# A change to a kernel

A Trainium2 kernel in Tile. Each change is traced through the code before it is run; then its result is given, and at the end why.

## The inputs

From the reference program:

~~~python
kernel_name = 'mk_gps_d2_gnn_r8_40cd40'
~~~

The reference program's inputs, by name, type and shape:

~~~text
x: float32 [1250, 512]
src: int32 [40000]
dst: int32 [40000]
edge_attr_8: float32 [40000, 8]
L0_gnn_Wq: float32 [512, 512]
L0_gnn_bq: float32 [512]
L0_gnn_Wk: float32 [512, 512]
L0_gnn_bk: float32 [512]
L0_gnn_Wv: float32 [512, 512]
L0_gnn_bv: float32 [512]
L0_gnn_Wo: float32 [512, 512]
L0_gnn_bo: float32 [512]
L0_gnn_ln_att_g: float32 [512]
L0_gnn_ln_att_b: float32 [512]
L0_gnn_ln_ff_g: float32 [512]
L0_gnn_ln_ff_b: float32 [512]
L0_gnn_W1: float32 [1024, 512]
L0_gnn_b1: float32 [1024]
L0_gnn_W2: float32 [512, 1024]
L0_gnn_b2: float32 [512]
L0_mix_Wq: float32 [512, 8, 64]
L0_mix_bq: float32 [8, 64]
L0_mix_Wk: float32 [512, 8, 64]
L0_mix_bk: float32 [8, 64]
L0_mix_Wv: float32 [512, 8, 64]
L0_mix_bv: float32 [8, 64]
L0_mix_Wo: float32 [8, 64, 512]
L0_mix_bo: float32 [512]
L0_mix_ln1_scale: float32 [512]
L0_mix_ln1_bias: float32 [512]
L0_mix_W1: float32 [512, 256]
L0_mix_b1: float32 [256]
L0_mix_W2: float32 [256, 512]
L0_mix_b2: float32 [512]
L0_mix_ln2_scale: float32 [512]
L0_mix_ln2_bias: float32 [512]
L0_ffn_ln_g: float32 [512]
L0_ffn_ln_b: float32 [512]
L0_ffn_Wq: float32 [512, 512]
L0_ffn_Wk: float32 [512, 512]
L0_ffn_Wv: float32 [512, 512]
L0_ffn_Wo: float32 [512, 512]
L0_ffn_qn_g: float32 [64]
L0_ffn_kn_g: float32 [64]
L0_ffn_gate_W: float32 [512, 8]
L0_ffn_gate_b: float32 [8]
L0_ffn_W1: float32 [8, 512, 256]
L0_ffn_b1: float32 [8, 256]
L0_ffn_W2: float32 [8, 256, 512]
L0_ffn_b2: float32 [8, 512]
L1_gnn_W_gcn: float32 [512, 512]
L1_gnn_b_gcn: float32 [512]
L1_gnn_W_dense: float32 [512, 512]
L1_gnn_b_dense: float32 [512]
L1_mix_w_qkv: float32 [1536, 512]
L1_mix_w_proj: float32 [512, 512]
L1_mix_b_proj: float32 [512]
L1_mix_w_q: float32 [8, 64]
L1_mix_w_k: float32 [8, 64]
L1_ffn_w_q: float32 [512, 512]
L1_ffn_keys: float32 [8, 256, 2, 32]
L1_ffn_weight_down_embed: float32 [8192, 512]
L1_ffn_weight_up_embed: float32 [8192, 512]
~~~

## The kernel

This version passes the check below. Parts that the changes do not touch are left out, as marked.

~~~python
import math
from contextlib import ExitStack
import numpy as np
import concourse.bass as bass
import concourse.tile as tile
from concourse import mybir
from concourse.masks import make_identity
from concourse._compat import with_exitstack
F32 = mybir.dt.float32
BF16 = mybir.dt.bfloat16
I32 = mybir.dt.int32
U32 = mybir.dt.uint32
AF = mybir.ActivationFunctionType
OP = mybir.AluOpType
AX = mybir.AxisListType
PSUM = bass.MemoryType.PSUM
DRAM = bass.MemoryType.DRAM
SYNC = mybir.DependencyInfo(mybir.DependencyClass.Sync, mybir.DependencyReason.DATA)
P = 128
N = 1250
NP = 1280
NT = NP // P
TAIL = N - (NT - 1) * P
C = 512
KC = C // P
H = 8
D = C // H
E = 40000
EF = E // P
EC = EF + 1
EREM = E - EF * P
B = 3
G = 2 * B
W3 = 3 * (H + 1)
CH = H + 1
NKEY = NP * NP
NB = -(-EC // B)
NROW = NKEY + (G + 1) * P
BIG = 1.0e30
LOWEST = -3.0e38
WSHIFT = 40.0
CHUNKS = ((0, 512), (512, 512), (1024, 256))
GROUPS = ((0, 4), (4, 4), (8, 2))
NEXP = 8
TOPK = 16
NKEYS = 256
# ... lines 47 to 51 left out
):
    COLS[_name] = (sum(n for _, n in COLS.values()), _n)
NCOL = sum(n for _, n in COLS.values())
# ... lines 55 to 58 left out
def tile_gps_layers(ctx: ExitStack, tc: tile.TileContext, a, out):
    nc = tc.nc
    const = ctx.enter_context(tc.tile_pool(name="const", bufs=1))
    s_psum = ctx.enter_context(ExitStack())
    psum = s_psum.enter_context(tc.tile_pool(name="psum", bufs=1, space=PSUM))
    dram = ctx.enter_context(tc.tile_pool(name="dram", bufs=1, space=DRAM))
    def ps_mm(shape=(P, 512), name="mm"):
        return psum.tile(list(shape), F32, tag="mm", bufs=3, name=name)
    def ps_pairs(name):
        return psum.tile([P, B, W3], F32, tag=name, bufs=2 if name == "even" else 1, name=name)
    def ps_tr(shape=(P, 512), name="tr"):
        return psum.tile(list(shape), F32, tag="tr", bufs=2, name=name)
    ident = const.tile([P, P], F32, name="ident")
    make_identity(nc, ident)
# ... lines 73 to 75 left out
    nc.gpsimd.iota(diff, pattern=[[1, P]], base=0, channel_multiplier=-1,
                   allow_small_or_imprecise_dtypes=True)
    tri_t = const.tile([P, P], F32, name="tri_t")
    nc.vector.tensor_scalar(tri_t, diff, 0.0, None, op0=OP.is_ge)
    identb = const.tile([P, P], BF16, name="identb")
    nc.vector.tensor_copy(identb, ident)
    onesb = const.tile([P, P], BF16, name="onesb")
    nc.vector.memset(onesb, 1.0)
    cspread = const.tile([P, 2, P], F32, name="cspread")
    nc.vector.memset(cspread, 0.0)
    for i in range(2):
        for e in range(2):
            r = 64 * i + 32 * e
            nc.vector.memset(cspread[r:r + 1, i, e * D:(e + 1) * D], 1.0)
    cmask = const.tile([P, P], F32, name="cmask")
    nc.vector.tensor_scalar(cmask, diff, 0.0, -BIG, op0=OP.is_gt, op1=OP.mult)
# ... lines 92 to 101 left out
    def load_w(pool, name, kc, n, tag="w", bufs=None, eng=nc.sync):
        t = pool.tile([P, kc, n], F32, tag=tag, name=name, bufs=bufs)
        eng.dma_start(t, a[name].rearrange("(c p) o -> p c o", p=P))
        return t
    def rsqrt(pool, v, shape, eps, name, tag="rs"):
        w = pool.tile(shape, F32, tag=tag + "w", name=name + "w")
        nc.vector.tensor_scalar_add(w, v, eps)
        s = pool.tile(shape, F32, tag=tag + "s", name=name + "s")
        nc.scalar.activation(s, w, AF.Sqrt)
        r = pool.tile(shape, F32, tag=tag + "r", name=name + "r")
        nc.vector.reciprocal(r, s)
        nc.vector.tensor_mul(s, r, r)
        nc.vector.tensor_mul(s, s, w)
        nc.vector.tensor_scalar(s, s, -0.5, 1.5, op0=OP.mult, op1=OP.add)
        nc.vector.tensor_mul(r, r, s)
        return r
    def norm_stats(pool, x_t, eps, name):
        st = pool.tile([P, 6], F32, tag="ln_st", name=name + "st")
        nc.vector.bn_stats(st, x_t)
        mv = pool.tile([P, 2], F32, tag="ln_mv", name=name + "mv")
        nc.vector.bn_aggr(mv, st)
        return mv[:, 0:1], rsqrt(pool, mv[:, 1:2], [P, 1], eps, name)
    def norm(pool, dst, x_t, eps, name):
        m, r = norm_stats(pool, x_t, eps, name)
        nc.vector.tensor_scalar(dst, x_t, m, r, op0=OP.subtract, op1=OP.mult)
    def norm_affine(pool, dst, x_t, eps, g, b, name):
        m, r = norm_stats(pool, x_t, eps, name)
        nc.vector.scalar_tensor_tensor(dst, x_t, m, g, op0=OP.subtract, op1=OP.mult)
        nc.vector.scalar_tensor_tensor(dst, dst, r, b, op0=OP.mult, op1=OP.add)
    def transposed(dst, tiles, t, gain=None, shift=None):
        ps = ps_tr((P, KC, P))
        for c in range(KC):
            nc.tensor.transpose(ps[:, c, :], tiles[:, c * P:(c + 1) * P], ident)
        to = dst[:, :, t * P:(t + 1) * P]
        if gain is None:
            nc.any.tensor_copy(to, ps)
        else:
            for c in range(KC):
                nc.vector.tensor_scalar(to[:, c, :], ps[:, c, :], col(gain, c), col(shift, c),
                                        op0=OP.mult, op1=OP.add)
    def mm(ps, pairs):
        for i, (l, r) in enumerate(pairs):
            nc.tensor.matmul(ps, lhsT=l, rhs=r, start=i == 0, stop=i == len(pairs) - 1)
    def node_mm(ps, xT, t, w, n0=0, n1=C):
        mm(ps, [(xT[:, c, t * P:(t + 1) * P], w[:, c, n0:n1]) for c in range(xT.shape[1])])
    def chan_mm(ps, w, m, xT, c0, cn):
        mm(ps, [(w[:, c, m * P:(m + 1) * P], xT[:, c, c0:c0 + cn]) for c in range(xT.shape[1])])
    adj = dram.tile([NROW, CH], F32, name="adj")
    key_d = dram.tile([EC, P], F32, name="key_d")
    cnt_d = dram.tile([NP, NP], F32, name="cnt_d")
# ... lines 152 to 158 stand in the diff
    s_edge = ctx.enter_context(ExitStack())
    pe = s_edge.enter_context(tc.tile_pool(name="edge", bufs=1, side="right"))
    s_tmp = ctx.enter_context(ExitStack())
    ptmp = s_tmp.enter_context(tc.tile_pool(name="edgetmp", bufs=1, side="right"))
    zrow = pe.tile([P, 1800], F32, name="zrow")
    nc.gpsimd.memset(zrow, 0.0)
    adj_p = adj[0:NKEY, :].rearrange("(p r) c -> p (r c)", p=P)
    step = 16 * 1800
    for z0 in range(0, NKEY * CH // P, step):
        nc.sync.dma_start(adj_p[:, z0:z0 + step].rearrange("p (a f) -> p a f", f=1800),
                            zrow[:, None, :].to_broadcast([P, 16, 1800]))
    nc.sync.dma_start(adj[NKEY:NROW, :].rearrange("(p r) c -> p (r c)", p=P), zrow[:, :(G + 1) * CH])
    def edge_column(name, src, width, dt, fill):
        t = ptmp.tile([P, EC, width] if width > 1 else [P, EC], dt, name=name)
        nc.vector.memset(t[:, EF], fill) if width > 1 else nc.vector.memset(t[:, EF:EC], fill)
        nc.scalar.dma_start(t[:, :EF], src[0:EF * P].rearrange(
            "(p j) k -> p j k" if width > 1 else "(p j) -> p j", j=EF))
        tail = src[EF * P:E]
        nc.scalar.dma_start(t[:EREM, EF] if width > 1 else t[:EREM, EF:EC],
                          tail if width > 1 else tail[:, None])
        return t
    src_i = edge_column("src_i", a["src"], 1, I32, 0)
    dst_i = edge_column("dst_i", a["dst"], 1, I32, 0)
    wgt = edge_column("wgt", a["edge_attr_8"], H, F32, -BIG)
    spare_i = pe.tile([P, G + 1], I32, name="spare_i")
    nc.gpsimd.iota(spare_i, pattern=[[P, G + 1]], base=NKEY, channel_multiplier=1)
# ... lines 185 to 196 stand in the diff
                            spare[:, None, :G].to_broadcast([P, EC // G, G]), op=OP.subtract)
    if whole < EC:
        nc.vector.tensor_tensor(keyrel[:, whole:], key[:, whole:], spare[:, :EC - whole], op=OP.subtract)
    for c0 in range(0, EC, P):
        cn = min(P, EC - c0)
        ps = ps_tr((P, P))
        nc.tensor.transpose(ps[:cn, :], key[:, c0:c0 + cn], ident)
        kt = ptmp.tile([P, P], F32, tag="kt", name="kt", bufs=2)
        nc.vector.tensor_copy(kt[:cn], ps[:cn, :])
        nc.scalar.dma_start(key_d[c0:c0 + cn, :], kt[:cn])
    mx = pe.tile([P, H], F32, name="mx")
    nc.vector.tensor_reduce(mx, wgt.rearrange("p j h -> p h j"), axis=AX.X, op=OP.max)
    ps = ps_tr((P, P))
    nc.tensor.transpose(ps[:H, :], mx, ident)
    mxt = pe.tile([H, 1], F32, name="mxt")
    nc.vector.tensor_reduce(mxt, ps[:H, :], axis=AX.X, op=OP.max)
    ps = ps_tr((P, P))
    nc.tensor.matmul(ps[:, :H], lhsT=mxt[:, 0:1].to_broadcast([H, P]), rhs=ident[:H, :H],
                     start=True, stop=True)
    nc.vector.tensor_scalar(mx, ps[:, :H], -1.0, WSHIFT, op0=OP.mult, op1=OP.add)
    nc.vector.tensor_tensor(wgt, wgt, mx[:, None, :].to_broadcast([P, EC, H]), op=OP.add)
    nc.scalar.activation(wgt, wgt, AF.Exp)
    w3 = pe.tile([P, EC, W3], BF16, name="w3")
    nc.gpsimd.memset(w3, 0.0)
    nc.gpsimd.memset(w3[:, :, H:H + 1], 1.0)
    for i in range(3):
        part = w3[:, :, i * CH:i * CH + H]
        nc.vector.tensor_copy(part, wgt)
        if i < 2:
            nc.vector.tensor_tensor(wgt, wgt, part, op=OP.subtract)
    upto = pe.tile([P, B, P], BF16, name="upto")
    nc.vector.memset(upto, 1.0)
    nc.vector.tensor_scalar(upto[:, B - 1, :], diff, 0.0, None, op0=OP.is_le)
    s_tmp.close()
    pew = s_edge.enter_context(tc.tile_pool(name="edgew", bufs=2, side="right"))
    scattered = []
    def scatter_edges():
        def load_keys(c0):
            cn = min(G + B, EC - c0)
            kr = pew.tile([P, (G + B) * P], F32, name="kr")
# ... lines 237 to 240 left out
        def add_pairs(acc, eq, n, weights, start):
            for k in range(n):
                nc.tensor.matmul(acc[:, k, :], lhsT=eq[:, k * P:(k + 1) * P], rhs=weights,
                                 start=start and k == 0, stop=True, skip_group_check=True)
        def own(acc, kr, k0, c0, g, cnt, fresh):
            for c in range(g):
                n = (c + 1) * P
                eq = pew.tile([P, B * P], BF16, name="eq", bufs=3)
                nc.vector.scalar_tensor_tensor(
                    eq[:, :n], kr[:, k0 * P:k0 * P + n], key[:, c0 + c:c0 + c + 1],
                    upto[:, B - 1 - c:, :].rearrange("p c x -> p (c x)"), op0=OP.is_equal, op1=OP.mult,
                    accum_out=cnt[:, c:c + 1])
                add_pairs(acc, eq, c + 1, w3[:, c0 + c, :], fresh and c == 0)
        def across(acc, kr, k0, n, c0, g, weights, cnt, fresh):
            for c in range(g):
                eq = pew.tile([P, B * P], BF16, name="eqx", bufs=3)
                nc.vector.tensor_scalar(eq[:, :n * P], kr[:, k0 * P:(k0 + n) * P],
                                        key[:, c0 + c:c0 + c + 1], None, op0=OP.is_equal, op1=OP.add,
                                        accum_out=cnt[:, c:c + 1])
                add_pairs(acc, eq, n, weights(c), fresh and c == 0)
        def scatter(acc, cnt, c0, g, place):
            tot = pew.tile([P, B, CH], F32, name="tot", bufs=NB)
            nc.vector.tensor_reduce(tot[:, :g], acc[:, :g].rearrange("p c (t n) -> p c n t", t=3),
                                    axis=AX.X, op=OP.add)
            row = pew.tile([P, B], F32, name="row")
            nc.vector.scalar_tensor_tensor(row[:, :g], cnt[:, :g], 1.0, keyrel[:, c0:c0 + g],
                                           op0=OP.is_equal, op1=OP.mult)
            idx = pew.tile([P, B], I32, name="idx", bufs=NB)
            nc.vector.tensor_tensor(idx[:, :g], row[:, :g], spare[:, place:place + g], op=OP.add)
            near, cur = (scattered[-1] if scattered else []), []
            for c in range(g):
                st = nc.gpsimd.indirect_dma_start(
                    out=adj, out_offset=bass.IndirectOffsetOnAxis(ap=idx[:, c:c + 1], axis=0),
                    in_=tot[:, c, :], in_offset=None, compute_op=OP.add)
                for x in cur + near:
                    tc.declare_no_dep(st.ins, x.ins, reason="rows of a batch and of the one next to it differ")
                for x in (scattered[-2] if len(scattered) > 1 else []):
                    tc.add_manual_dep(st.ins, x.ins.name, SYNC, reason="rows of batches may agree")
                cur.append(st)
            scattered.append(cur)
        even = None
        for c0 in range(0, EC, G):
            g = min(B, EC - c0)
            o0 = c0 + g
            og = min(B, EC - o0)
            n0 = o0 + og
            ng = min(B, EC - n0)
            kr = load_keys(c0)
            acc = even or ps_pairs("even")
            cnt = pew.tile([P, B], F32, name="cnte")
            own(acc, kr, 0, c0, g, cnt, even is None)
# ... lines 292 to 294 left out
            scatter(acc, cnt, c0, g, 0)
            even = None
            if og:
                odd = ps_pairs("odd")
                own(odd, kr, g, o0, og, cnts[:, 1], True)
                if ng:
                    wx = pew.tile([P, B, W3], BF16, name="wx")
                    nc.vector.scalar_tensor_tensor(
                        wx[:, :og], cnts[:, 0, :og, None].to_broadcast([P, og, W3]), 0.0,
                        w3[:, o0:o0 + og, :], op0=OP.is_equal, op1=OP.mult)
                    even = ps_pairs("even")
                    across(even, kr, g + og, ng, o0, og, lambda c: wx[:, c, :], cnts[:, 2], True)
                cnt = pew.tile([P, B], F32, name="cnto")
                nc.vector.tensor_reduce(cnt[:, :og], cnts[:, :3 if ng else 2, :og].rearrange("p k c -> p c k"),
                                        axis=AX.X, op=OP.add)
                scatter(odd, cnt, o0, og, B)
            yield
    edges = scatter_edges()
    def pump(n):
        for _ in range(n):
            next(edges, None)
    with tc.tile_pool(name="mix", bufs=1) as pm, tc.tile_pool(name="mixw", bufs=2) as pw:
# ... lines 317 to 320 left out
        wk = load_w(pm, "L0_mix_Wk", KC, C, bufs=2, eng=nc.scalar)
        wv = load_w(pm, "L0_mix_Wv", KC, C, bufs=2, eng=nc.scalar)
# ... lines 323 to 344 left out
        va = pm.tile([P, NT, H, D + 1], F32, tag="c", name="va")
        nc.gpsimd.memset(va[:, :, :, D:D + 1], 1.0)
        for t in range(NT):
            ps = ps_mm()
            node_mm(ps, xnT, t, wk)
            nc.vector.tensor_tensor(kp[:, t, :], ps, bke, op=OP.add)
            nc.vector.tensor_scalar_max(kp[:, t, :], kp[:, t, :], eps)
            ps = ps_mm()
            node_mm(ps, xnT, t, wv)
            nc.vector.tensor_tensor(va[:, t, :, :D], ps.rearrange("p (h d) -> p h d", h=H),
                                    row("mix_bv").rearrange("p (h d) -> p h d", h=H), op=OP.add)
            pump(1)
        kv = pm.tile([P, KC, 2, D + 1], F32, name="kv")
        nc.gpsimd.memset(kv, 0.0)
        for j in range(KC):
            ps = ps_mm((P, 2, D + 1), name="kvps")
            for t in range(NT):
                n = TAIL if t == NT - 1 else P
                nc.tensor.matmul(ps, lhsT=kp[:n, t, j * P:(j + 1) * P], rhs=va[:n, t, 2 * j:2 * j + 2, :],
                                 start=t == 0, stop=t == NT - 1)
            nc.any.tensor_copy(kv[:D, j, 0, :], ps[:D, 0, :])
            nc.any.tensor_copy(kv[D:, j, 1, :], ps[D:, 1, :])
            pump(1)
        wq = load_w(pm, "L0_mix_Wq", KC, C, bufs=2)
        qpT = pm.tile([P, KC, NP], F32, tag="c", name="qpT")
        for c0, cn in CHUNKS:
            for m in range(KC):
                ps = ps_mm()
# ... lines 373 to 376 left out
        wo = load_w(pm, "L0_mix_Wo", KC, C, bufs=2)
        w1 = load_w(pm, "L0_mix_W1", KC, 256, bufs=2)
# ... lines 379 to 381 left out
        hT = pm.tile([P, KC, NP], F32, tag="a", name="hT")
        for t in range(NT):
            tc0 = slice(t * P, (t + 1) * P)
            at = pw.tile([P, H, D], F32, tag="at", name="at")
            rden = pw.tile([P, H], F32, tag="rden", name="rden")
            for i in range(2):
                ps = ps_mm((P, 4, D + 1), name="num")
# ... lines 389 to 391 left out
                nc.vector.reciprocal(rden[:, 4 * i:4 * i + 4], ps[:, :, D])
                nc.vector.tensor_tensor(at[:, 4 * i:4 * i + 4, :], ps[:, :, :D],
                                        rden[:, 4 * i:4 * i + 4, None].to_broadcast([P, 4, D]), op=OP.mult)
            aT = pw.tile([P, KC, P], F32, tag="aT", name="aT")
            transposed(aT, at.rearrange("p h d -> p (h d)"), 0)
            ps = ps_mm()
            node_mm(ps, aT, 0, wo)
# ... lines 399 to 403 left out
        w2 = load_w(pm, "L0_mix_W2", 2, C, bufs=2)
        hid = pm.tile([P, 2, NP], F32, tag="c", name="hid")
        for c0, cn in CHUNKS:
            for m in range(2):
                ps = ps_mm()
                chan_mm(ps[:, :cn], w1, m, hT, c0, cn)
                nc.scalar.activation(hid[:, m, c0:c0 + cn], ps[:, :cn], AF.Relu, bias=col("mix_b1", m))
            pump(1)
        for t in range(NT):
            x_t = load_x(t)
            ps = ps_mm()
            node_mm(ps, hid, t, w2)
# ... lines 416 to 418 left out
            norm_affine(pw, f, f, 1e-6, row("ln2_s"), b2b, "ln2")
            nc.vector.tensor_tensor(f, f, x_t, op=OP.add)
            nc.sync.dma_start(xm_d[t * P:(t + 1) * P, :], f)
            pump(1)
    def half(e):
        return slice(e * D, (e + 1) * D)
    s_gkv = ctx.enter_context(ExitStack())
    pg = s_gkv.enter_context(tc.tile_pool(name="gkv", bufs=1))
    kT = pg.tile([P, KC, NP], F32, name="kT")
    va = pg.tile([P, NT, C], F32, name="gva")
    with tc.tile_pool(name="gqkv", bufs=2) as pq:
        gbv = rows_bc(pq, a["gnn_rows"][0:2], 2, name="gbv")
        wk = load_w(pq, "gnn_WkT", KC, C, bufs=3)
        wq = load_w(pq, "gnn_WqT", KC, C, bufs=3)
        wv = load_w(pq, "gnn_WvT", KC, C, bufs=3)
        zT = pq.tile([P, KC, NP], F32, name="zT", bufs=1)
        for t in range(NT):
            z = pq.tile([P, C], F32, tag="z", name="z")
            norm(pq, z, xn[:, t, :], 1e-5, "lnz")
            transposed(zT, z, t, "att_g", "att_b")
            xb = pq.tile([P, C], F32, tag="xb", name="xb")
            nc.vector.tensor_tensor(xb, xn[:, t, :], gbv[:, 1, :], op=OP.add)
            nc.scalar.dma_start(xb_d[t * P:(t + 1) * P, :], xb)
        for c0, cn in CHUNKS:
            for m in range(KC):
                ps = ps_mm()
                chan_mm(ps[:, :cn], wk, m, zT, c0, cn)
                nc.vector.tensor_scalar(kT[:, m, c0:c0 + cn], ps[:, :cn], col("gnn_bk", m), None, op0=OP.add)
                ps = ps_mm()
                chan_mm(ps[:, :cn], wq, m, zT, c0, cn)
                qs = pq.tile([P, 512], F32, tag="qs", name="qs", bufs=3)
                nc.scalar.activation(qs[:, :cn], ps[:, :cn], AF.Identity, bias=col("gnn_bq", m))
                nc.sync.dma_start(q_d[:, m, c0:c0 + cn], qs[:, :cn])
                pump(1)
        for t in range(NT):
            ps = ps_mm()
            node_mm(ps, zT, t, wv)
            nc.vector.tensor_tensor(va[:, t, :], ps, gbv[:, 0, :], op=OP.add)
            pump(1)
        pump(EC)
# ... lines 459 to 611 stand in the diff
        return psum.tile(list(shape), F32, tag="acc", bufs=2, name=name)
    pxn = ctx.enter_context(tc.tile_pool(name="xn2", bufs=1))
    X = ctx.enter_context(tc.tile_pool(name="X", bufs=1)).tile([P, NT, C], F32, name="X")
# ... lines 615 to 623 stand in the diff
        for c0, cn in CHUNKS:
            hT = pw.tile([P, 8, 512], F32, tag="hT", name="hT")
            for m in range(8):
                ps = ps_mm()
                chan_mm(ps[:, :cn], w1, m, zT, c0, cn)
                nc.scalar.activation(hT[:, m, :cn], ps[:, :cn], AF.Silu, bias=col("gnn_b1", m))
            for t in range(c0 // P, (c0 + cn) // P):
                xm = pw.tile([P, C], F32, tag="xm", name="xm", bufs=3)
                nc.scalar.dma_start(xm, xm_d[t * P:(t + 1) * P, :])
                ps = ps_mm()
                node_mm(ps, hT, t - c0 // P, w2)
                nc.vector.tensor_tensor(X[:, t, :], ps, X[:, t, :], op=OP.add)
                nc.vector.tensor_tensor(X[:, t, :], X[:, t, :], xm, op=OP.add)
    with tc.tile_pool(name="fy", bufs=1) as py:
        yT = py.tile([P, KC, NP], F32, name="yT")
        s_psum.close()
        with (tc.tile_pool(name="fatt", bufs=1) as pf, tc.tile_pool(name="fattw", bufs=2) as pw,
              tc.tile_pool(name="fpsum", bufs=1, space=PSUM) as psum):
            def ps_pair(name):
                return psum.tile([P, 2, 512], F32, tag="pair", bufs=2, name=name)
            wk = load_w(pf, "L0_ffn_Wk", KC, C, bufs=3)
            wv = load_w(pf, "L0_ffn_Wv", KC, C, bufs=3)
            wq = load_w(pf, "L0_ffn_Wq", KC, C, bufs=3)
            gains = pf.tile([P, 2], F32, name="gains")
            g0 = COLS["qn_g"][0]
            for e in range(2):
                nc.sync.dma_start(gains[e * D:(e + 1) * D, :], a["cols"][:D, g0:g0 + 2])
            nc.vector.tensor_scalar_mul(gains, gains, 8.0)
            hxT = pxn.tile([P, KC, NP], F32, tag="xn", name="hxT")
            qT = pf.tile([P, KC, NP], F32, name="fqT")
            kT = pf.tile([P, KC, NP], F32, name="fkT")
            va = pf.tile([P, NT, C], F32, name="fva")
            sh = pf.tile([P, KC, NP], BF16, name="fsh")
            svs = [pf.tile([P, KC, 2, D], BF16, name=f"fsv{i}") for i in range(2)]
            for sv in svs:
                nc.gpsimd.memset(sv, 0.0)
            def unit_heads(dst, t, w, gain, name):
                ps = psum.tile([P, C], F32, tag="mm", bufs=1, name="mm")
                node_mm(ps, hxT, t, w)
# ... lines 663 to 665 left out
                nc.vector.tensor_reduce(ss, sq.rearrange("p (h d) -> p h d", h=H), axis=AX.X, op=OP.add)
                r = rsqrt(pw, ss, [P, H], 1e-12, name, tag="l2")
                u = pw.tile([P, H, D], F32, tag="u", name="u")
                nc.vector.tensor_tensor(u, ps.rearrange("p (h d) -> p h d", h=H),
                                        r[:, :, None].to_broadcast([P, H, D]), op=OP.mult)
                pt = ps_pair("ut")
                for m in range(KC):
                    nc.tensor.transpose(pt[:, 0, m * P:(m + 1) * P],
                                        u[:, 2 * m:2 * m + 2, :].rearrange("p h d -> p (h d)"), ident)
                nc.scalar.activation(dst[:, :, t * P:(t + 1) * P],
                                     pt[:, 0, :].rearrange("p (m n) -> p m n", m=KC), AF.Copy, scale=gain)
            for t in range(NT):
                z = pw.tile([P, C], F32, tag="z", name="z")
                norm(pw, z, X[:, t, :], 1e-5, "lna")
                norm(pw, z, z, 1e-5, "lnb")
                pt = ps_pair("hx")
                for c in range(KC):
                    nc.tensor.transpose(pt[:, 0, c * P:(c + 1) * P], z[:, c * P:(c + 1) * P], ident)
                for c in range(KC):
                    nc.vector.tensor_scalar(hxT[:, c, t * P:(t + 1) * P], pt[:, 0, c * P:(c + 1) * P],
                                            col("hx_g", c), col("hx_b", c), op0=OP.mult, op1=OP.add)
                ps = ps_pair("v")
                node_mm(ps[:, 0, :], hxT, t, wv)
                nc.scalar.copy(va[:, t, :], ps[:, 0, :])
                unit_heads(kT, t, wk, gains[:, 1:2], "kn")
                unit_heads(qT, t, wq, gains[:, 0:1], "qn")
            wo = load_w(pf, "L0_ffn_Wo", KC, C, bufs=3)
            def half(e):
                return slice(e * D, (e + 1) * D)
            def find_max(t):
                groups = [(k0, min(512, (t + 1) * P - k0)) for k0 in range(0, (t + 1) * P, 512)]
                ng = len(groups) + 1
                mxc = pw.tile([P, H, ng], F32, tag=f"mxc{ng}", name="mxc")
                for m in range(KC):
                    for i, (k0, kn) in enumerate(groups):
                        st = ps_pair("sc")
                        for e in range(2):
                            nc.tensor.matmul(st[:, e, :kn], lhsT=qT[half(e), m, t * P:(t + 1) * P],
                                             rhs=kT[half(e), m, k0:k0 + kn], start=True, stop=True)
                        last = i == len(groups) - 1
                        n = kn - P if last else kn
                        if n:
                            nc.vector.tensor_reduce(mxc[:, 2 * m:2 * m + 2, i], st[:, :, :n],
                                                    axis=AX.X, op=OP.max)
                        if last:
                            for e in range(2):
                                junk = pw.tile([P, P], BF16, tag="junk", name="junk")
                                for x in ([ng - 1] if n else [i, ng - 1]):
                                    nc.vector.tensor_tensor_reduce(
                                        out=junk, in0=st[:, e, n:kn], in1=cmask, scale=1.0, scalar=LOWEST,
                                        op0=OP.add, op1=OP.max, accum_out=mxc[:, 2 * m + e, x:x + 1])
                mx = pw.tile([P, H], F32, tag="mx", name="mx")
                nc.vector.tensor_reduce(mx, mxc, axis=AX.X, op=OP.max)
                sv = svs[t % 2]
                hi = sv[:, :, :, 0]
                mv = mx.rearrange("p (m e) -> p m e", m=KC)
                nc.vector.tensor_scalar_mul(hi, mv, -1.0)
                nc.vector.scalar_tensor_tensor(sv[:, :, :, 1], mv, -1.0, hi, op0=OP.mult, op1=OP.subtract)
                pt = psum.tile([P, KC, P], BF16, tag="mm", bufs=1, name="shT")
                for m in range(KC):
                    nc.tensor.transpose(pt[:, m, :], sv[:, m].rearrange("p e d -> p (e d)"), identb)
                nc.scalar.copy(sh[:, :, t * P:(t + 1) * P], pt)
            def attend(c0, cn):
                attT = pw.tile([P, KC, 512], F32, tag="attT", name="attT", bufs=1)
                jn = (c0 + cn) // P
                for g in range(2):
                    av = [psum.tile([P, 512], F32, tag="av", bufs=2, name="av") for _ in range(2)]
                    dn = psum.tile([P, 512], F32, tag="dn", bufs=1, name="dn")
                    for j in range(jn):
                        s0 = max(c0, j * P)
                        n = c0 + cn - s0
                        es = []
                        for i in range(2):
                            m = 2 * g + i
                            st = ps_pair("st")
                            for e in range(2):
                                nc.tensor.matmul(st[:, e, :n], lhsT=kT[half(e), m, j * P:(j + 1) * P],
                                                 rhs=qT[half(e), m, s0:s0 + n], start=True, stop=False)
                            for e in range(2):
                                nc.tensor.matmul(st[:, e, :n], lhsT=onesb[half(e), :],
                                                 rhs=sh[half(e), m, s0:s0 + n], start=False, stop=True)
                            ex = pw.tile([P, 2, 512], F32, tag="ex", name="ex", bufs=4)
                            nc.scalar.activation(ex[:, :, :n], st[:, :, :n], AF.Exp, scale=0.125)
# ... lines 749 to 753 left out
                        to = slice(s0 - c0, cn)
                        for i in range(2):
                            for e in range(2):
                                hd = 2 * (2 * g + i) + e
# ... lines 758 to 764 left out
                    rd = pw.tile([P, 512], F32, tag="rd", name="rd")
                    nc.vector.reciprocal(rd[:, :cn], dn[:, :cn])
                    for i in range(2):
                        bc = psum.tile([P, 512], F32, tag="mm", bufs=1, name="bc")
                        nc.tensor.matmul(bc[:, :cn], lhsT=cspread[:, i, :], rhs=rd[:, :cn],
                                         start=True, stop=True)
                        bs = pw.tile([P, 512], F32, tag="bs", name="bs")
# ... lines 772 to 781 left out
        psum = s_psum.enter_context(tc.tile_pool(name="psum2", bufs=1, space=PSUM))
        with tc.tile_pool(name="moe", bufs=1) as pf, tc.tile_pool(name="moew", bufs=2) as pw:
# ... lines 784 to 807 left out
            for e in range(NEXP):
# ... lines 809 to 812 left out
                for c0, cn in CHUNKS:
                    hT = pw.tile([P, 2, 512], F32, tag="hT", name="hT", bufs=3)
                    for m in range(2):
                        ps = ps_mm()
                        chan_mm(ps[:, :cn], w1, m, yT, c0, cn)
                        nc.scalar.activation(hT[:, m, :cn], ps[:, :cn], AF.Gelu_apprx_tanh,
                                             bias=col("moe_b1", 2 * e + m))
# ... lines 820 to 824 left out
    with tc.tile_pool(name="l1", bufs=1) as pl, tc.tile_pool(name="l1w", bufs=2) as pw:
# ... lines 826 to 841 left out
        ps = ps_mm()
# ... lines 843 to 921 left out
        ps = ps_tr((P, NT))
# ... lines 923 to 940 left out
    with tc.tile_pool(name="peer", bufs=1) as pl, tc.tile_pool(name="peerw", bufs=2) as pw:
# ... lines 942 to 946 left out
        tiles = {}
# ... lines 948 to 967 left out
        def choose(t):
# ... lines 969 to 971 left out
            for r in range(4):
                for i in range(2):
                    hd = 4 * i + r
# ... lines 975 to 983 left out
            sc = pw.tile([P, H, TOPK, TOPK], F32, tag="sc", name="sc")
# ... lines 985 to 987 left out
        def weigh_experts(t):
            qT, sc = tiles.pop(t)
# ... lines 990 to 994 left out
            ex = pw.tile([P, H, NKEYS], F32, tag="ex", name="ex")
# ... lines 996 to 1001 left out
            den = pw.tile([P, H], F32, tag="den", name="den")
# ... lines 1003 to 1032 left out
def laid_out(i):
# ... lines 1034 to 1037 left out
    def half(x):
        y = np.zeros((P, 1), np.float32)
        y[:D, 0] = x
        return y
# ... lines 1042 to 1091 left out
~~~

## The check

Each version is built for the chip and then run in the instruction-level simulator with its race detector on. The run must end, and the outputs must be finite and agree with the reference within bounds. A version can fail by a data race, a semaphore race, a deadlock, NaN or inf, wrong values, a read of memory that it has not written, or a refusal by the build. The simulator fills memory that was never written with NaN and refuses most reads of bytes that still belong to an earlier tile. Tile gives a tile its slot at its first write; tiles of one tag take their slots in the order in which the code first writes them, while other ready work may be reordered; a deadlock over slots is found when the kernel is built.

## Change 1, to the kernel above

~~~diff
--- before.py
+++ after.py
@@ -152,7 +152,7 @@
     q_d = dram.tile([P, KC, NP], F32, name="q_d")
     xm_d = dram.tile([NP, C], F32, name="xm_d")
     xb_d = dram.tile([NP, C], F32, name="xb_d")
-    x1_d = dram.tile([NP, C], F32, name="x1_d")
+    att_d = dram.tile([P, KC, NP], F32, name="att_d")
     s_xn = ctx.enter_context(ExitStack())
     pxn = s_xn.enter_context(tc.tile_pool(name="xn", bufs=1, side="right"))
     xn = pxn.tile([P, NT, C], F32, tag="xn", name="xn")
@@ -185,12 +185,12 @@
     spare = pe.tile([P, G + 1], F32, name="spare")
     nc.vector.tensor_copy(spare, spare_i)
     key = pe.tile([P, EC], F32, name="key")
-    srcf = pe.tile([P, EC], F32, name="srcf")
-    nc.vector.tensor_copy(srcf, src_i)
-    nc.vector.tensor_copy(key, dst_i)
-    nc.vector.scalar_tensor_tensor(key, key, float(NP), srcf, op0=OP.mult, op1=OP.add)
+    dstf = pe.tile([P, EC], F32, name="dstf")
+    nc.vector.tensor_copy(dstf, dst_i)
+    nc.vector.tensor_copy(key, src_i)
+    nc.vector.scalar_tensor_tensor(key, key, float(NP), dstf, op0=OP.mult, op1=OP.add)
     nc.vector.tensor_copy(key[EREM:, EF:EC], spare[EREM:, G:G + 1])
-    keyrel = srcf
+    keyrel = dstf
     whole = EC // G * G
     nc.vector.tensor_tensor(keyrel[:, :whole].rearrange("p (s g) -> p s g", g=G),
                             key[:, :whole].rearrange("p (s g) -> p s g", g=G),
@@ -459,153 +459,118 @@
     s_edge.close()
     s_xn.close()
     s_psum.close()
-    SW = 256
-    adj_v = adj[0:NKEY, :].rearrange("(d s) c -> d (s c)", s=NP)
+    adj_v = adj[0:NKEY, :].rearrange("(s d) c -> s (d c)", d=NP)
     with (tc.tile_pool(name="gatt", bufs=1) as pa, tc.tile_pool(name="gattw", bufs=2) as pw,
           tc.tile_pool(name="gpsum", bufs=1, space=PSUM) as psum):
-        def ps_pair(name):
-            return psum.tile([P, 2, 512], F32, tag="pair", bufs=2, name=name)
-        def ps_one(shape=(P, 512), dt=F32, name="one"):
-            return psum.tile(list(shape), dt, tag="one", bufs=1, name=name)
-        wo = load_w(pa, "gnn_WoT", KC, C)
-        svs = [pa.tile([P, KC, 2, D], BF16, name=f"gsv{i}") for i in range(2)]
-        for sv in svs:
-            nc.gpsimd.memset(sv, 0.0)
-        pick = pa.tile([P, 2, 32], F32, name="pick")
-        nc.vector.memset(pick, 0.0)
-        for i in range(2):
-            nc.vector.memset(pick[:, i, i:i + 1], 1.0)
-        pid = pa.tile([P, 1], F32, name="pid")
-        nc.gpsimd.iota(pid, pattern=[[0, 1]], base=0, channel_multiplier=1,
-                       allow_small_or_imprecise_dtypes=True)
-        spread = pa.tile([P, KC, P], F32, name="gspread")
+        spread = pa.tile([H, KC, P], F32, name="gspread")
         for m in range(KC):
             for e in range(2):
+                nc.vector.tensor_copy(spread[:, m, half(e)],
+                                      ident[:H, 2 * m + e:2 * m + e + 1].to_broadcast([H, D]))
+        tiles, scores, weights = {}, {}, {}
+        def load_tile(t):
+            sl = pw.tile([P, NP, CH], F32, tag="slab", name="slab")
+            ld = nc.sync.dma_start(sl.rearrange("p d c -> p (d c)"), adj_v[t * P:(t + 1) * P, :])
+            for x in scattered[-2] + scattered[-1]:
+                tc.add_manual_dep(ld.ins, x.ins.name, SYNC, reason="all edges are in")
+            q = pw.tile([P, KC, P], F32, tag="q", name="q")
+            nc.sync.dma_start(q, q_d[:, :, t * P:(t + 1) * P])
+            tiles[t] = [sl, q]
+        def count(t):
+            cnt = pa.tile([P, NP], F32, name="cnt")
+            nc.scalar.copy(cnt, tiles[t][0][:, :, H])
+            nc.scalar.dma_start(cnt_d[t * P:(t + 1) * P, :], cnt)
+            none = pw.tile([P, NP], BF16, tag="none", name="none")
+            nc.vector.tensor_scalar(none, cnt, 0.0, -BIG, op0=OP.is_equal, op1=OP.mult)
+            den = pw.tile([P, H], F32, tag="den", name="den")
+            tiles[t] += [none, den]
+        def score(t, m):
+            q = tiles[t][1]
+            sc = psum.tile([P, 2 * NP], F32, tag="sc", name="sc")
+            for e, d0, dn in ((0, 1024, 256), (1, 256, 512), (0, 0, 512), (1, 768, 512), (0, 512, 512), (1, 0, 256)):
+                nc.tensor.matmul(sc[:, e * NP + d0:e * NP + d0 + dn], lhsT=q[half(e), m, :],
+                                 rhs=kT[half(e), m, d0:d0 + dn], start=True, stop=True, skip_group_check=True)
+            scores[t, m] = sc
+        def exponentials(t, m):
+            none, sc, exs = tiles[t][2], scores.pop((t, m)), []
+            low = pw.tile([P, 2], F32, tag="low", name="low")
+            for e in range(2):
+                ex = pw.tile([P, NP], F32, tag="ex", name="ex", bufs=4)
+                nc.vector.tensor_tensor_reduce(
+                    out=ex, in0=sc[:, e * NP:(e + 1) * NP], in1=none, scale=-0.125, scalar=-LOWEST,
+                    op0=OP.add, op1=OP.min, accum_out=low[:, e:e + 1])
+                exs.append(ex)
+            nc.vector.scalar_tensor_tensor(low, low, 0.01 * BIG, low, op0=OP.is_lt, op1=OP.mult)
+            for e in range(2):
+                nc.scalar.activation(exs[e], exs[e], AF.Exp, bias=low[:, e:e + 1], scale=-1.0)
+            scores[t, m] = exs
+        def weigh(t, m):
+            sl, den = tiles[t][0], tiles[t][3]
+            exs = scores.pop((t, m))
+            for e in range(2):
                 hd = 2 * m + e
-                nc.vector.tensor_scalar(spread[:, m, half(e)], pid.to_broadcast([P, D]),
-                                        float(32 * (hd % 4) + hd // 4), None, op0=OP.is_equal)
-        def load_slabs(s0):
-            slabs = []
+                nc.vector.scalar_tensor_tensor(exs[e], exs[e], 1.0, sl[:, :, hd], op0=OP.mult, op1=OP.mult,
+                                               accum_out=den[:, hd:hd + 1])
+            weights[t, m] = exs
+        def turn(t, m):
+            turned = []
+            for ex in weights.pop((t, m)):
+                wT = pw.tile([P, NT, P], F32, tag="wT", name="wT", bufs=4)
+                for d0, dn in GROUPS:
+                    ps = psum.tile([P, 4, P], F32, tag="tr", bufs=2, name="tr")
+                    for k in range(dn):
+                        nc.tensor.transpose(ps[:, k, :], ex[:, (d0 + k) * P:(d0 + k + 1) * P], ident)
+                    nc.scalar.copy(wT[:, d0:d0 + dn, :], ps[:, :dn])
+                turned.append(wT)
+            weights[t, m] = turned
+        def values(t, m):
+            if m == 0:
+                tiles[t].append(psum.tile([P, KC, P], F32, tag="av", name="av"))
+            av, turned = tiles[t][4], weights.pop((t, m))
             for d in range(NT):
-                sl = pw.tile([P, SW, CH], F32, tag="slab", name="slab", bufs=11)
-                ld = nc.sync.dma_start(sl.rearrange("p s c -> p (s c)"),
-                                       adj_v[d * P:(d + 1) * P, s0 * CH:(s0 + SW) * CH])
-                for x in scattered[-2] + scattered[-1]:
-                    tc.add_manual_dep(ld.ins, x.ins.name, SYNC, reason="all edges are in")
-                slabs.append(sl)
-            return slabs
-        def find_max(s0, slabs):
-            q = pw.tile([P, KC, SW], F32, tag="q", name="q")
-            nc.scalar.dma_start(q, q_d[:, :, s0:s0 + SW])
-            sh = pw.tile([P, KC, SW], BF16, tag="sh", name="sh")
-            for i in range(SW // P):
-                t = s0 // P + i
-                mine = slice(i * P, (i + 1) * P)
-                cnt = pa.tile([P, NP], F32, name="cnt")
-                none = pw.tile([P, NP], BF16, tag="none", name="none")
-                mxc = pw.tile([P, H, len(CHUNKS)], F32, tag="mxc", name="mxc")
-                for g, (d0, dn) in enumerate(GROUPS):
-                    ps = ps_one((P, 4, P), name="cntps")
-                    for k in range(dn):
-                        nc.tensor.transpose(ps[:, k, :], slabs[d0 + k][:, mine, H], ident)
-                    to = slice(d0 * P, (d0 + dn) * P)
-                    nc.scalar.copy(cnt[:, to], ps.rearrange("p d x -> p (d x)")[:, :dn * P])
-                    nc.vector.tensor_scalar(none[:, to], cnt[:, to], 0.0, -BIG, op0=OP.is_equal, op1=OP.mult)
-                    for m in range(KC):
-                        st = ps_pair("sc")
-                        for e in range(2):
-                            nc.tensor.matmul(st[:, e, :dn * P], lhsT=q[half(e), m, mine],
-                                             rhs=kT[half(e), m, to], start=True, stop=True)
-                        for e in range(2):
-                            junk = pw.tile([P, 512], BF16, tag="junk", name="junk")
-                            nc.vector.tensor_tensor_reduce(
-                                out=junk[:, :dn * P], in0=st[:, e, :dn * P], in1=none[:, to], scale=1.0,
-                                scalar=LOWEST, op0=OP.add, op1=OP.max,
-                                accum_out=mxc[:, 2 * m + e, g:g + 1])
-                nc.scalar.dma_start(cnt_d[t * P:(t + 1) * P, :], cnt)
-                mx = pw.tile([P, H], F32, tag="mx", name="mx")
-                nc.vector.tensor_reduce(mx, mxc, axis=AX.X, op=OP.max)
-                nc.vector.scalar_tensor_tensor(mx, mx, -0.1 * BIG, mx, op0=OP.is_gt, op1=OP.mult)
-                sv = svs[i]
-                hi = sv[:, :, :, 0]
-                mv = mx.rearrange("p (m e) -> p m e", m=KC)
-                nc.vector.tensor_scalar_mul(hi, mv, -1.0)
-                nc.vector.scalar_tensor_tensor(sv[:, :, :, 1], mv, -1.0, hi, op0=OP.mult, op1=OP.subtract)
-                pt = ps_one((P, KC, P), BF16, "shT")
-                for m in range(KC):
-                    nc.tensor.transpose(pt[:, m, :], sv[:, m].rearrange("p e d -> p (e d)"), identb)
-                nc.scalar.copy(sh[:, :, mine], pt)
-            return q, sh
-        def attend(s0, slabs, q, sh):
-            avs = [psum.tile([P, 2, SW], F32, tag="av", bufs=2, name="av") for _ in range(2)]
-            dn = psum.tile([P, SW], F32, tag="dn", bufs=1, name="dn")
-            for d in range(0, NT, 2):
-                for g in range(2):
-                    exs = []
-                    for i in range(2):
-                        m = 2 * g + i
-                        st = ps_pair("st")
-                        for e in range(2):
-                            nc.tensor.matmul(st[:, e, :], lhsT=onesb[half(e), :],
-                                             rhs=sh[half(e), m, None, :].to_broadcast([D, 2, SW]),
-                                             start=True, stop=False, skip_group_check=True)
-                        for k in range(2):
-                            for e in range(2):
-                                nc.tensor.matmul(st[:, e, k * SW:(k + 1) * SW],
-                                                 lhsT=kT[half(e), m, (d + k) * P:(d + k + 1) * P],
-                                                 rhs=q[half(e), m, :], start=False, stop=k == 1,
-                                                 skip_group_check=True)
-                        ex = pw.tile([P, 2, SW, 2], F32, tag="ex", name="ex", bufs=3)
-                        nc.scalar.activation(ex.rearrange("p k s e -> p e (k s)"), st, AF.Exp, scale=0.125)
-                        for k in range(2):
-                            nc.vector.scalar_tensor_tensor(ex[:, k], ex[:, k], 2.0,
-                                                           slabs[d + k][:, :, 2 * m:2 * m + 2],
-                                                           op0=OP.min, op1=OP.mult)
-                        exs.append(ex)
-                    for i in range(2):
-                        for k in range(2):
-                            for e in range(2):
-                                hd = 2 * (2 * g + i) + e
-                                nc.tensor.matmul(avs[g][half(e), i, :],
-                                                 lhsT=va[:, d + k, hd * D:(hd + 1) * D], rhs=exs[i][:, k, :, e],
-                                                 start=d + k == 0 and i == 0, stop=d + k == NT - 1,
-                                                 skip_group_check=True)
-                    for k in range(2):
-                        for i in range(2):
-                            for e in range(2):
-                                r = 64 * i + 32 * e
-                                nc.tensor.matmul(dn[r:r + 32, :], lhsT=pick[:, g, :], rhs=exs[i][:, k, :, e],
-                                                 start=d + k == 0 and g == 0,
-                                                 stop=d + k == NT - 1 and g == 1, skip_group_check=True)
-            rd = pw.tile([P, SW], F32, tag="rd", name="rd")
-            nc.scalar.copy(rd, dn)
-            nc.vector.scalar_tensor_tensor(rd, rd, 0.0, rd, op0=OP.is_equal, op1=OP.add)
-            nc.vector.reciprocal(rd, rd)
-            attT = pa.tile([P, KC, SW], F32, name="attT")
+                for e in range(2):
+                    hd = 2 * m + e
+                    nc.tensor.matmul(av[half(e), m, :], lhsT=va[:, d, hd * D:(hd + 1) * D], rhs=turned[e][:, d, :],
+                                     start=m == 0 and d == 0, stop=d == NT - 1, skip_group_check=True)
+        def finish(t):
+            den, av = tiles.pop(t)[3:]
+            nc.vector.scalar_tensor_tensor(den, den, 0.0, den, op0=OP.is_equal, op1=OP.add)
+            nc.vector.reciprocal(den, den)
+            ps = psum.tile([P, 4, P], F32, tag="tr", bufs=2, name="tr")
+            nc.tensor.transpose(ps[:H, 0, :], den, ident)
+            rd = pw.tile([H, P], F32, tag="rd", name="rd")
+            nc.scalar.copy(rd, ps[:H, 0, :])
+            ps = psum.tile([P, KC, P], F32, tag="tr", bufs=2, name="tr")
             for m in range(KC):
-                bc = ps_one(name="bc")
-                nc.tensor.matmul(bc[:, :SW], lhsT=spread[:, m, :], rhs=rd, start=True, stop=True)
-                bs = pw.tile([P, SW], F32, tag="bs", name="bs")
-                nc.scalar.copy(bs, bc[:, :SW])
-                nc.vector.tensor_tensor(attT[:, m, :], avs[m // 2][:, m % 2, :], bs, op=OP.mult)
-            for i in range(SW // P):
-                t = s0 // P + i
-                x1 = pw.tile([P, C], F32, tag="x1", name="x1")
-                nc.scalar.dma_start(x1, xb_d[t * P:(t + 1) * P, :])
-                ps = ps_one()
-                node_mm(ps, attT, i, wo)
-                nc.vector.tensor_tensor(x1, ps, x1, op=OP.add)
-                nc.sync.dma_start(x1_d[t * P:(t + 1) * P, :], x1)
-        slabs = load_slabs(0)
-        qsh = find_max(0, slabs)
-        for s0 in range(0, NP, SW):
-            nxt = s0 + SW < NP
-            now, nqsh = slabs, qsh
-            if nxt:
-                slabs = load_slabs(s0 + SW)
-            attend(s0, now, *nqsh)
-            if nxt:
-                qsh = find_max(s0 + SW, slabs)
+                nc.tensor.matmul(ps[:, m, :], lhsT=spread[:, m, :], rhs=rd, start=m == 0, stop=True,
+                                 skip_group_check=True)
+            bs = pa.tile([P, KC, P], F32, name="bs")
+            nc.scalar.copy(bs, ps)
+            attT = pw.tile([P, KC, P], F32, tag="attT", name="attT")
+            nc.vector.tensor_tensor(attT, av, bs, op=OP.mult)
+            nc.scalar.dma_start(att_d[:, :, t * P:(t + 1) * P], attT)
+        load_tile(0)
+        steps = [(t, m) for t in range(NT) for m in range(KC)]
+        n = len(steps)
+        score(*steps[0])
+        for i in range(n + 2):
+            if i < n:
+                t, m = steps[i]
+                if m == 0:
+                    if t + 1 < NT:
+                        load_tile(t + 1)
+                    count(t)
+                exponentials(t, m)
+            if i > 1:
+                turn(*steps[i - 2])
+            if i + 1 < n:
+                score(*steps[i + 1])
+            if i > 1:
+                values(*steps[i - 2])
+                if steps[i - 2][1] == KC - 1:
+                    finish(steps[i - 2][0])
+            if 0 < i <= n:
+                weigh(*steps[i - 1])
     s_gkv.close()
     psum = s_psum.enter_context(tc.tile_pool(name="psum2", bufs=1, space=PSUM))
     def ps_acc(shape=(P, 512), name="acc"):
@@ -615,9 +580,16 @@
     with tc.tile_pool(name="gff", bufs=1) as pf, tc.tile_pool(name="gffw", bufs=2) as pw:
         w1 = load_w(pf, "gnn_W1T", KC, 1024, tag="w1")
         w2 = load_w(pf, "gnn_W2T", 8, C, tag="w2")
+        wo = load_w(pf, "gnn_WoT", KC, C)
         zT = pf.tile([P, KC, NP], F32, name="zT2")
         for t in range(NT):
-            nc.sync.dma_start(X[:, t, :], x1_d[t * P:(t + 1) * P, :])
+            attT = pw.tile([P, KC, P], F32, tag="attT", name="attT")
+            nc.sync.dma_start(attT, att_d[:, :, t * P:(t + 1) * P])
+            xb = pw.tile([P, C], F32, tag="xb", name="xb")
+            nc.scalar.dma_start(xb, xb_d[t * P:(t + 1) * P, :])
+            ps = ps_mm()
+            node_mm(ps, attT, 0, wo)
+            nc.vector.tensor_tensor(X[:, t, :], ps, xb, op=OP.add)
             z = pw.tile([P, C], F32, tag="z", name="z")
             norm(pw, z, X[:, t, :], 1e-5, "lnf")
             transposed(zT, z, t, "ff_g", "ff_b")
~~~

### Trace

**1. The diff, hunk by hunk.**
- Hunk 1: DRAM tile `x1_d` [NP, C] becomes `att_d` [P, KC, NP].
- Hunk 2: `key` becomes `src*NP + dst`; `keyrel` aliases `dstf`.
- Hunk 3: `adj_v` rows become sources. The attention is rewritten with queries on partitions. PSUM tags are `sc`, `tr` (bufs 2) and `av`. SBUF tags are `slab`, `q`, `cnt`, `none`, `den`, `low`, `ex` (4), `wT` (4), `rd`, `bs`, `attT`. `spread` shrinks to [8, 4, 128]. A new pipelined loop drives it.
- Hunk 4: the `wo` projection moves into `gff`, reading `att_d` and `xb_d`.

**2. Key orientation.** Row `src*1280 + dst` of `adj` matches `"(s d) c -> s (d c)"`. The largest key, about 1.64 M, is exact in fp32. Before, `slabs[d0+k][:, mine, H]` had dst on partitions and was transposed, so `cnt_d` rows were sources. Now `tiles[t][0][:, :, H]` has sources on partitions directly, so `cnt_d` keeps its layout. Queries are still sources and keys destinations. `dstf` is read by the `key` op before `keyrel` overwrites it.

**3. Waits removed.** The manual edges on `scattered[-2] + scattered[-1]` reappear in `load_tile`. The `x1_d` round trip is gone; `att_d` is written by ten `finish` calls, columns 0..1279, and read as a tracked DRAM tile.

**4. PSUM space.** `sc` is 2560 × 4 = 10,240 B, 5 banks. `tr` is 2 × 2,048 B, 2 banks. `av` is 2,048 B, 1 bank. The total is 16,384 B, exactly 8 banks, after `s_psum.close()`.

**5. `score`: do outputs cross banks, and do row tiles collide?** `half(e)` selects row tile 0 or 64. In issue order, columns and banks are:
- (0,1024,256): 1024–1279, bank 2
- (1,256,512): 1536–2047, bank 3
- (0,0,512): 0–511, bank 0
- (1,768,512): 2048–2559, bank 4
- (0,512,512): 512–1023, bank 1
- (1,0,256): 1280–1535, bank 2

No output crosses a bank, and all 2560 columns are written. The second `start=True` in bank 2 clears bits, not data, and nothing accumulates, so the values stand.

Bank 2, however, gets a write from row tile 0 (first matmul) and one from row tile 64 (sixth), on all four quadrants, inside one tile. The Trainium skill, "PSUM — Partial Sum Buffer", states that different row tiles may not access one bank at the same time and that software must synchronise them. Queue order is the only printed ordering, and `skip_group_check=True` concerns accumulation groups. The printed old code put each `e` in its own bank of `st[:, e, :]`.

Do the four matmuls between them close it? The Trainium skill, "TensorE: Matmul & The Clock Gate", states that matmuls start and end in program order and that different row groups run concurrently. The third and fifth use row tile 0, so they stream after the first; the sixth starts after the fifth starts. The first has then streamed its 256 columns a full 512-column matmul earlier. That argues against a physical overlap, but it is no semaphore. The Trainium skill does not say whether a same-row-tile matmul in between counts as synchronisation. The suspicion stays open as possible.

**6. SBUF space in the attention.** `kT` + `gva` take 40,960 B. `slab` takes 2 × 46,080 = 92,160. `ex` and `wT` take 20,480 each. `cnt` 5,120, `none` 5,120, `q` 4,096, `attT` 4,096, `spread` 2,048, `bs` 2,048, `rd` 1,024. The sum is 197,632 B plus small tiles and `const`, against about 212,992. Part of `const` is left out; the printed part is near 3.5 KiB. The old version held 11 × 9,216 = 101,376 B of slabs plus 8 KiB of `wo`, 12 KiB of `ex`, and about 30 KiB more, near 194 KiB-scale, so growth is a few KiB. It fits on the printed lines.

**7. Slots, run by hand.** Trip i does `exponentials(i)`, `turn(i-2)`, `score(i+1)`, `values(i-2)`, `weigh(i-1)`.
- `ex`, 4 slots: step 0 takes two at i=0, step 1 two at i=1. At i=2 step 2 needs step 0's pair, whose last readers are the transposes of `turn(0)`, later in program order. Those need `weigh(0)` (trip 1), `tr` slots and the scalar copies. Is that a cycle? `tr` and `wT` are free of step 2. The scheduler reorders ready work, so the copies of `turn(0)` go ahead of the Exp of step 2, which waits on its slot. `score(3)` waits for `sc`, released after `exponentials(2)`, which waits only on `turn(0)`. No cycle forms.
- `slab`, 2 slots: `load_tile(2)` at i=4 needs slab 0, last read by `weigh(0,3)` at the end of i=4. That needs step 3's `ex`, written at i=3 after `turn(1)`. Nothing there needs slab 2. `q` for tile 2 needs `q` 0, released after `score(0,3)`.
- `den`, 2 slots: first written in `weigh(t,0)` at i=4t+1, freed in `finish(t)` at i=4t+5. `den` of t+1 is written at 4t+5, so two suffice.
- `av`, 1 slot: `finish(t)` at 4t+5 precedes `values(t+1,0)` at 4t+6.
- Last trips: i=39 skips `score`; i=40 weighs step 39; i=41 turns it, accumulates and finishes tile 9.

The slots close, with the `ex` ring depending on reordering.

**8. `values` accumulation.** At m=0, d=0, e=0 starts on partitions 0–63 and e=1 on 64–127, disjoint quadrants. For m≥1 the first write finds its columns' bits clear and overwrites; d=1..9 add. Both contract over 128 rows, so there is one row tile. In `finish`, `start=m == 0` works likewise with K=8.

**9. Softmax numbers.** The printed old call uses `scale=1.0`, so the place of `scale` is not shown; read as `(in0 + in1)·scale`, `ex = -0.125(s + none)` and `low = -0.125·max`. Then `exp(-ex + low) = exp(0.125(s - max))`, at most 1. Masked entries give `exp(-1.25e29) = 0`. A row without edges has `low` = 1.25e29 > 1e28, which is zeroed; all weights are 0, `den` becomes 1, and the output is 0. Pad rows 1250–1279 follow that path.

**10. Operands and first reads.** The reduce has one PSUM input; so have `tensor_tensor(attT, av, bs)` and `X = ps + xb`. `low` has both columns written before its read; `den` has all 8 before `finish`. `rd` reads only `ps[:H, 0, :]`, which the transpose writes. `spread[h, m, half(e)]` is 1 for h = 2m+e, matching `av`'s partitions. `wT` is filled by groups 0–3, 4–7, 8–9.

**11. `gff`.** `wo` adds 8 KiB, `attT` 4 KiB, `xb` 4 KiB. With `w1`, `w2` 32 KiB, `zT2` 20, `X` 20, `hT` 32, `xn2` 20, the total stays far below the limit. `node_mm(ps, attT, 0, wo)` contracts four chunks as before.

**12. Weighing.** Indices, values, slots and space close. No fault is certain. The riskiest access is the sixth matmul of `score` into bank 2 from row tile 64; the tuple order, which puts `(0, 0, 512)` and `(0, 512, 512)` between the two writes, separates them on the array but adds no wait. A skill rule demands software synchronisation there and none is printed, so a reported bank conflict is the likeliest first failure, ahead of a slot deadlock or lack of space. The forecast is a data race, with a pass close behind.

Verdict before the run: it fails with a data race (chance of passing: 46 in 100).

### Result

The version failed with a data race.

~~~text
PsumBankConflict: PSUM bank conflict (core 0): PE WRITE(sc_6917) and the earlier PE WRITE(sc_6917) both use PSUM bank 2, partitions 0-31, and nothing orders them: the earlier instruction is PE instruction #3704 and engine PE is only synchronized with PE instructions through #3703. PSUM collision: two Tensor Engine matmuls from different row tiles (stationary operands at SBUF partitions 0 and 64, tiling mode 64x128) write the same PSUM bank quadrant (partitions 0-127 and 0-127) without ordering. The PE array runs different row tiles of one tiling mode concurrently; on trn2 this is NRT error 1004 (PSUM_COLLISION) at 4 or more fp32 columns per matmul and silently wrong sums at 1-2 columns.
Prior Instruction I-6918 :  PE Matmult wait:S[DVE_49]>=1668 out=[dt.float32@sc_6917_set+1024:[[2560, 128], [1, 256]]] in=[dt.float32@kT_5607_set+1024:[[5120, 64], [1, 256]], dt.float32@q_6915_set:[[512, 64], [1, 128]]] start_tensor_calc=True stop_tensor_calc=True tile_size=(64, 128) tile_position=(0, 0) 
Current Instruction I-6923 :  PE Matmult out=[dt.float32@sc_6917_set+1280:[[2560, 128], [1, 256]]] in=[dt.float32@kT_5607_set+327680:[[5120, 64], [1, 256]], dt.float32@q_6915_set+32768:[[512, 64], [1, 128]]] start_tensor_calc=True stop_tensor_calc=True tile_size=(64, 128) tile_position=(64, 0)  update:S[PE_49]+=6
~~~

## Trying a fix

Step 5 found it: I-6918, row tile 0, writes `sc` columns 1024–1279; I-6923, row tile 64, writes 1280–1535 of the same bank 2, unordered. The two heads need separate banks, hence `sc` at three banks each; `tr` must give up one.

~~~diff
--- before.py
+++ after.py
@@ -487,8 +487,9 @@
         def score(t, m):
             q = tiles[t][1]
-            sc = psum.tile([P, 2 * NP], F32, tag="sc", name="sc")
-            for e, d0, dn in ((0, 1024, 256), (1, 256, 512), (0, 0, 512), (1, 768, 512), (0, 512, 512), (1, 0, 256)):
-                nc.tensor.matmul(sc[:, e * NP + d0:e * NP + d0 + dn], lhsT=q[half(e), m, :],
-                                 rhs=kT[half(e), m, d0:d0 + dn], start=True, stop=True, skip_group_check=True)
+            sc = psum.tile([P, 2, 3 * 512], F32, tag="sc", name="sc")
+            for d0, dn in CHUNKS:
+                for e in range(2):
+                    nc.tensor.matmul(sc[:, e, d0:d0 + dn], lhsT=q[half(e), m, :],
+                                     rhs=kT[half(e), m, d0:d0 + dn], start=True, stop=True)
             scores[t, m] = sc
         def exponentials(t, m):
@@ -498,5 +499,5 @@
                 ex = pw.tile([P, NP], F32, tag="ex", name="ex", bufs=4)
                 nc.vector.tensor_tensor_reduce(
-                    out=ex, in0=sc[:, e * NP:(e + 1) * NP], in1=none, scale=-0.125, scalar=-LOWEST,
+                    out=ex, in0=sc[:, e, :NP], in1=none, scale=-0.125, scalar=-LOWEST,
                     op0=OP.add, op1=OP.min, accum_out=low[:, e:e + 1])
                 exs.append(ex)
@@ -518,5 +519,5 @@
                 wT = pw.tile([P, NT, P], F32, tag="wT", name="wT", bufs=4)
                 for d0, dn in GROUPS:
-                    ps = psum.tile([P, 4, P], F32, tag="tr", bufs=2, name="tr")
+                    ps = psum.tile([P, 4, P], F32, tag="tr", bufs=1, name="tr")
                     for k in range(dn):
                         nc.tensor.transpose(ps[:, k, :], ex[:, (d0 + k) * P:(d0 + k + 1) * P], ident)
@@ -537,9 +538,9 @@
             nc.vector.scalar_tensor_tensor(den, den, 0.0, den, op0=OP.is_equal, op1=OP.add)
             nc.vector.reciprocal(den, den)
-            ps = psum.tile([P, 4, P], F32, tag="tr", bufs=2, name="tr")
+            ps = psum.tile([P, 4, P], F32, tag="tr", bufs=1, name="tr")
             nc.tensor.transpose(ps[:H, 0, :], den, ident)
             rd = pw.tile([H, P], F32, tag="rd", name="rd")
             nc.scalar.copy(rd, ps[:H, 0, :])
-            ps = psum.tile([P, KC, P], F32, tag="tr", bufs=2, name="tr")
+            ps = psum.tile([P, KC, P], F32, tag="tr", bufs=1, name="tr")
             for m in range(KC):
                 nc.tensor.matmul(ps[:, m, :], lhsT=spread[:, m, :], rhs=rd, start=m == 0, stop=True,
~~~

Head 0 now owns the first three banks of `sc` and head 1 the next three, and `CHUNKS` cross no bank; the 256 spare columns per head are never read. PSUM is 6 + 1 + 1 = 8 banks. The new risk is the single `tr` slot: each tile in it is copied out before the next is written, and no copy waits on a later one, so no deadlock is expected. Wrong values hidden behind the race remain possible. Chance of passing: 86 in 100.

The patched version passed the check.

The run confirms that separate banks per head clear the conflict and that one `tr` slot brings no deadlock; it was not on a chip. The patch cures the fault: row tiles 0 and 64 no longer share a bank of `sc`. It gives up the second `tr` slot, so the next transposes wait until the previous tile has been copied out. The printed change shows no other place to mend.

## Why change 1 failed

The rule comes from the message and from the Trainium skill, "PSUM — Partial Sum Buffer": different row tiles may not access one bank at the same time, and software must synchronise them. Before the change, `ps_pair` gave each `e` its own bank in `st[:, e, :]`.

Harm on a chip is unclear: overlapping writes raise error 1004, but two matmuls of row tile 0 stand between this pair (not run).

The trace in hindsight. Step 5 decided it: it named the first and sixth matmul, bank 2 and row tiles 0 and 64, and step 12 ranked that first. The result settles the doubt left open there, for the checker only: the matmuls in between do not count as ordering.

Step 6 is false in "about 30 KiB more": the printed old `q`, `sh`, `cnt`, `none`, `junk`, `gspread`, `rd`, `attT`, `bs`, `x1` sum to 8+4+5+5+2+2+2+4+2+4 = 38 KiB, and the two `gsv` tiles add 2 KiB. With 99 KiB of slabs, 8 of `wo`, 12 of `ex` and 40 of `kT` and `gva`, the old version held about 199 KiB. The new sum of 197,632 B is 193 KiB, so "near 194 KiB-scale" and "growth is a few KiB" are false as well: the space shrinks by about 6 KiB. The conclusion that it fits stands.

The build of the failing version closed the space and slot doubts of steps 6 and 7, and the patched version passed with one `tr` slot fewer. Step 6 rested on a partly left-out `const`. Step 9 rested on a guessed place of `scale`; the pass agrees with that reading.

To carry over. When a change packs the outputs of matmuls whose operands start at different partitions (here row tiles 0 and 64) into one PSUM tile, map every output to its bank of 512 fp32 columns and its quadrants, and check that no quadrant of a bank gets writes from two row tiles of one tiling mode without a wait or an explicit drain. With two heads side by side, a per-head width such as 1280 that is not a multiple of 512 makes one bank shared, and other matmuls issued between the two writes do not satisfy the check.
